# A change to a kernel

A Trainium2 kernel in Tile for eight cores. Each change is traced through the code before it is run; then its result is given, and at the end why.

## The inputs

From the reference program:

~~~python
kernel_name = 'mk_seq_preln_d1_jaxref_r8_b6d8a0'
~~~

The reference program's inputs, by name, type and shape, before any split over the cores:

~~~text
L0_attn_x: bfloat16 [16, 512, 128]
L0_attn_wq: bfloat16 [128, 128]
L0_attn_wk: bfloat16 [128, 128]
L0_attn_wv: bfloat16 [128, 128]
L0_attn_wo: bfloat16 [128, 128]
L0_ffn_wqkv: bfloat16 [2, 128, 1536]
L0_ffn_q_scale: bfloat16 [2, 64]
L0_ffn_k_scale: bfloat16 [2, 64]
L0_ffn_wo: bfloat16 [2, 512, 128]
L0_ffn_ln_g: bfloat16 [2, 128]
L0_ffn_ln_b: bfloat16 [2, 128]
L0_ffn_w1: bfloat16 [2, 128, 682]
L0_ffn_b1: bfloat16 [2, 682]
L0_ffn_w2: bfloat16 [2, 341, 128]
L0_ffn_b2: bfloat16 [2, 128]
~~~

## The kernel

This version passes the check below.

~~~python
import math
from contextlib import ExitStack
import numpy as np
import ml_dtypes
import concourse.tile as tile
from concourse import bass, mybir
BF = mybir.dt.bfloat16
F32 = mybir.dt.float32
I32 = mybir.dt.int32
ACTF = mybir.ActivationFunctionType
ALU = mybir.AluOpType
NB, S, D, HS = 2, 512, 128, 256
HID = 341
RG = [list(range(8))]
CH = ((0, 128), (128, 128), (256, 85))
def input_shard_spec():
    return {"L0_attn_x": (("core_a", "core_b", "hbm"), None, None)}
def _tables():
    bf = ml_dtypes.bfloat16
    c = {}
    c["ident"] = np.eye(128)
    c["cmat"] = np.eye(128) - 1.0 / 128
    c["inv128"] = np.full((128, 1), 1.0 / 128)
    sel = np.zeros((128, 2))
    sel[:64, 0] = 1
    sel[64:, 1] = 1
    c["sel"] = sel
    pos = np.arange(S)
    fr = 1.0 / 10000.0 ** (np.arange(0, 8, 2) / 8.0)
    ang = np.repeat(pos[:, None] * fr[None, :], 2, axis=-1)
    cos, sin = np.cos(ang).T, np.sin(ang).T
    kinds = {"q": "ABAB", "k": "AABB"}
    tabs = {}
    for nm, parts in kinds.items():
        perm = np.zeros((128, 4, 4, 4, 8))
        tab = np.zeros((4, 4, 8, S))
        for p, kind in enumerate(parts):
            for d in range(8):
                tab[:, p, d] = cos[d] if kind == "A" else sin[d]
                for g in range(4):
                    for j in range(4):
                        base = (4 * g + j) * 8
                        if kind == "A":
                            perm[base + d, g, j, p, d] = 1.0
                        elif d % 2 == 0:
                            perm[base + d + 1, g, j, p, d] = -1.0
                        else:
                            perm[base + d - 1, g, j, p, d] = 1.0
        c["perm" + nm] = perm.reshape(128, 512)
        tabs[nm] = tab.reshape(128, S)
    c["tabq"], c["tabk"] = tabs["q"], tabs["k"]
    half = np.arange(0, 64, 2)
    inv = 1.0 / 10000.0 ** (half / 64.0)
    f = pos[:, None] * inv[None, :]
    base = (half + 0.4 * 64) / (1.4 * 64)
    scale = base[None, :] ** ((pos - S // 2) / 32.0)[:, None]
    def dup(a):
        a = np.concatenate([a, a], axis=1).T
        return np.concatenate([a, a], axis=0)
    rot = np.zeros((128, 128))
    for h in range(2):
        for d in range(32):
            rot[h * 64 + d + 32, h * 64 + d] = -1.0
            rot[h * 64 + d, h * 64 + d + 32] = 1.0
    c["rot"] = rot
    esel = np.zeros((128, 8, 128))
    for i in range(8):
        for h in range(2):
            esel[2 * i + h, i, 64 * h:64 * h + 64] = 1
    c["esel"] = esel.reshape(128, -1)
    c["cq"], c["ck"] = dup(np.cos(f) * scale), dup(np.cos(f) / scale)
    c["sq"], c["sk"] = dup(np.sin(f) * scale), dup(np.sin(f) / scale)
    return {k: np.ascontiguousarray(v.astype(np.float32).astype(bf)) for k, v in c.items()}
def kernel(tc, ins, outs):
    nc = tc.nc
    out = outs[0]
    P = 128
    tabs = _tables()
    names = list(tabs)
    off = {}
    o = 0
    for n in names:
        off[n] = o
        o += tabs[n].shape[1]
    packed = np.concatenate([tabs[n] for n in names], axis=1)
    cst_d = nc.inline_tensor(packed, name="cst_pack")
    with ExitStack() as es:
        cp = es.enter_context(tc.sbuf_pool(name="consts", bufs=1))
        wk = es.enter_context(tc.sbuf_pool(name="work", bufs=2))
        fw = es.enter_context(tc.sbuf_pool(name="fw", bufs=2))
        a1p = es.enter_context(tc.sbuf_pool(name="a1p", bufs=2))
        sm = es.enter_context(tc.sbuf_pool(name="sm", bufs=4))
        ps_s = es.enter_context(tc.psum_pool(name="ps_s", bufs=2))
        ps_m = es.enter_context(tc.psum_pool(name="ps_m", bufs=3))
        ps_a = es.enter_context(tc.psum_pool(name="ps_a", bufs=1))
        def pm(shape=(P, 512), dt=F32):
            return ps_m.tile(list(shape), dt, name="pm", tag="pm")
        def psc(shape=(P, 2, 512)):
            return ps_s.tile(list(shape), F32, name="sc", tag="sc")
        x_sb = cp.tile([P, NB, 4, D], BF, name="x_sb")
        xin = ins["L0_attn_x"].rearrange("b (t p) d -> p b t d", p=P)
        C = {}
        grp = (("ident", "cmat", "inv128", "sel"), ("permq", "permk"), ("tabq", "tabk"), ("rot", "esel"), ("cq", "ck", "sq", "sk"))
        hold = (cp, fw, cp, cp, fw)
        def cload(eng, gi):
            a = off[grp[gi][0]]
            e = off[grp[gi][-1]] + tabs[grp[gi][-1]].shape[1]
            kw = {} if hold[gi] is cp else {"tag": "qkA", "bufs": 3}
            t = hold[gi].tile([P, e - a], BF, name=f"cst{gi}", **kw)
            for n in grp[gi]:
                C[n] = t[:, off[n] - a:off[n] - a + tabs[n].shape[1]]
            eng.dma_start(out=t[:], in_=cst_d[:, a:e])
            return t
        w1a = cp.tile([P, 4, D], BF, name="w1a")
        nc.sync.dma_start(out=x_sb[:, 0], in_=xin[:, 0])
        cload(nc.scalar, 0)
        for i, n in enumerate(("wq", "wk")):
            nc.sync.dma_start(out=w1a[:, i, :], in_=ins["L0_attn_" + n][:, :])
        cload(nc.scalar, 1)
        for i, n in enumerate(("wv", "wo")):
            nc.sync.dma_start(out=w1a[:, 2 + i, :], in_=ins["L0_attn_" + n][:, :])
        tab1 = cload(nc.scalar, 2)
        nc.sync.dma_start(out=x_sb[:, 1], in_=xin[:, 1])
        rows = cp.tile([20, P], BF, name="rows")
        nc.gpsimd.memset(rows[:], 0.0)
        for i, (n, a, e, c) in enumerate((("q_scale", 0, 64, 0), ("q_scale", 0, 64, 64), ("k_scale", 0, 64, 0), ("k_scale", 0, 64, 64),
                                          ("ln_g", 0, P, 0), ("ln_b", 0, P, 0))):
            k = (0, 0, 1, 1, 2, 3)[i]
            nc.sync.dma_start(out=rows[2 * k:2 * k + 2, c:c + e - a], in_=ins["L0_ffn_" + n][:, a:e])
        for part in range(2):
            for i, (a, n) in enumerate(CH):
                k = 4 + 3 * part + i
                nc.sync.dma_start(out=rows[2 * k:2 * k + 2, 0:n], in_=ins["L0_ffn_b1"][:, part * HID + a:part * HID + a + n])
        wqkv = cp.tile([P, 2, 1536], BF, name="wqkv")
        w1r = cp.tile([P, 2, 2 * HID], BF, name="w1r")
        wo2 = cp.tile([P, 2, 4, D], BF, name="wo2")
        w2 = cp.tile([P, 2, 3, D], BF, name="w2")
        nc.sync.dma_start(out=wqkv[:, 0], in_=ins["L0_ffn_wqkv"][0])
        cload(nc.sync, 3)
        cload(nc.sync, 4)
        nc.sync.dma_start(out=wo2[:].rearrange("p l g n -> p (l g) n"), in_=ins["L0_ffn_wo"].rearrange("l (g p) n -> p (l g) n", p=P))
        nc.sync.dma_start(out=w1r[:], in_=ins["L0_ffn_w1"].rearrange("l d n -> d l n"))
        nc.gpsimd.memset(w2[:, :, 2, :], 0.0)
        for l in range(2):
            nc.sync.dma_start(out=w2[:, l, 0:2, :], in_=ins["L0_ffn_w2"][l, 0:256, :].rearrange("(g p) n -> p g n", p=P))
        nc.sync.dma_start(out=w2[0:85, :, 2, :], in_=ins["L0_ffn_w2"][:, 256:341, :].rearrange("l p n -> p l n"))
        nc.sync.dma_start(out=w2[96:97, :, 2, :], in_=ins["L0_ffn_b2"][:, :].unsqueeze(0))
        nc.sync.dma_start(out=wqkv[:, 1], in_=ins["L0_ffn_wqkv"][1])
        one = cp.tile([1, 1], BF, name="one")
        nc.vector.memset(one[:], 1.0)
        eps5 = cp.tile([P, 1], F32, name="eps5")
        nc.vector.memset(eps5[:], 1e-5)
        x1T = [cp.tile([P, NB, HS], F32, name=f"x1T{h}") for h in range(2)]
        xfT = [cp.tile([P, NB, HS], F32, name=f"xfT{h}") for h in range(2)]
        kTs, vos, ves, rnTs = {}, {}, {}, {}
        for b in range(NB):
            rnTs[b] = cp.tile([P, HS], BF, name=f"rnT{b}")
            nc.gpsimd.memset(rnTs[b][:], 0.0)
            for l in range(2):
                kTs[b, l] = cp.tile([P, 4, 64 + S], BF, name=f"kT{b}{l}")
                nc.gpsimd.memset(kTs[b, l][:, :, 0:64], 0.0)
                vos[b, l] = cp.tile([P, 4, 8, 65], BF, name=f"vo{b}{l}")
                nc.gpsimd.memset(vos[b, l][:, :, :, 64:65], 1.0)
                ves[b, l] = cp.tile([P, 4, 8, 65], BF, name=f"ve{b}{l}")
                nc.gpsimd.memset(ves[b, l][0:64, 0, :, :], 0.0)
        hids = []
        for h in range(2):
            hid = cp.tile([P, 3, S], BF, name=f"hid{h}")
            nc.gpsimd.memset(hid[64:128, 2, :], 0.0)
            nc.gpsimd.memset(hid[96:97, 2, :], 1.0)
            hids.append(hid)
        carry = [cp.tile([P, NB, 1], BF, name=f"carry{s}") for s in range(4)]
        id32 = cp.tile([P, P], F32, name="id32")
        nc.gpsimd.tensor_copy(id32[:], C["ident"])
        wT = {}
        for i, n in enumerate(("q", "k")):
            pt = pm()
            nc.tensor.matmul(pt[:], lhsT=w1a[:, i, :], rhs=C["perm" + n], start=True, stop=True)
            wT[n] = cp.tile([P, 512], BF, name="wT" + n)
            nc.vector.tensor_copy(wT[n][:], pt[:])
        wvo = cp.tile([P, 2, D], BF, name="wvo")
        pt = pm((P, 2, D))
        for i in range(2):
            nc.tensor.matmul(pt[:, i, :], lhsT=w1a[:, 2 + i, :], rhs=C["ident"], start=True, stop=True)
        nc.vector.tensor_copy(wvo[:], pt[:])
        def group(*gens):
            gens = list(gens)
            while gens:
                for g in list(gens):
                    try:
                        next(g)
                    except StopIteration:
                        gens.remove(g)
        EXPSET = "natural_log_exp_and_others"
        def rsq(dst, src, eps, n):
            ln = sm.tile([P, n], F32, name="ln")
            nc.scalar.activation(ln[:], src, ACTF.Ln, bias=eps)
            nc.scalar.activation(dst, ln[:], ACTF.Exp, scale=-0.5)
        A1 = {}
        def proj1(b):
            xs = x_sb[:, b]
            st = sm.tile([P, 4, 6], F32, name="st")
            mv = sm.tile([P, 4, 2], F32, name="mv")
            for t in range(4):
                nc.vector.bn_stats(out=st[:, t, :], in_=xs[:, t, :])
            for t in range(4):
                nc.vector.bn_aggr(out=mv[:, t, :], in_=st[:, t, :])
            rs = sm.tile([P, 4], F32, name="rs")
            yield 2.5, 0.0
            rsq(rs[:], mv[:, :, 1], eps5[:], 4)
            xn = a1p.tile([P, 4, D], BF, name="xn")
            for t in range(4):
                nc.vector.tensor_scalar(xn[:, t, :], xs[:, t, :], mv[:, t, 0:1], rs[:, t:t + 1],
                                        op0=ALU.subtract, op1=ALU.mult)
            pt = pm(dt=BF)
            for t in range(4):
                nc.tensor.transpose(pt[:, t * P:(t + 1) * P], xn[:, t, :], C["ident"])
            xnT = a1p.tile([P, S], BF, name="xnT")
            nc.vector.tensor_copy(xnT[:], pt[:])
            v = cp.tile([P, 4, 16, 9], BF, name=f"v{b}")
            nc.gpsimd.memset(v[:, :, :, 8:9], 1.0)
            qk = cp.tile([P, 4, 2, S], BF, name=f"qk{b}")
            A1[b] = (qk, v)
            yield 0.5, 0.3
            def qkp(g):
                pt = psc()
                for i, n in enumerate(("q", "k")):
                    nc.tensor.matmul(pt[:, i, :], lhsT=wT[n][:, g * P:(g + 1) * P], rhs=xnT[:], start=True, stop=True)
                nc.vector.tensor_tensor(qk[:, g], pt[:], tab1[:].rearrange("p (a s) -> p a s", a=2),
                                        op=ALU.mult)
            qkp(0)
            pv = pm((P, 4, D))
            for t in range(4):
                nc.tensor.matmul(pv[:, t, :], lhsT=xnT[:, t * P:(t + 1) * P], rhs=wvo[:, 0, :], start=True, stop=True)
            nc.vector.tensor_copy(v[:, :, :, 0:8], pv[:].rearrange("p t (h d) -> p t h d", d=8))
            yield 0.2, 0.0
            for g in range(1, 4):
                qkp(g)
                yield 0.4, 0.0
        def attn1(b, h):
            qk, v = A1[b]
            av = ps_a.tile([P, 2, 16, 9], F32, name="av", tag="pa")
            units = (((0, 256), (1, 128)),) if h == 0 else (((0, 256), (1, 256)), ((2, 256), (3, 128)))
            def avs(g, js, where):
                for i, j in enumerate(js):
                    hd = 4 * g + j
                    for q2 in range(2):
                        qt = 2 * h + q2
                        for kt in range(qt + 1):
                            pr, pi, w = where[kt]
                            c0 = w - HS + q2 * P
                            nc.tensor.matmul(av[:, q2, hd, :], lhsT=pr[:, i, pi + c0:pi + c0 + P], rhs=v[:, kt, hd, :],
                                             start=(kt == 0), stop=(kt == qt))
            pend = []
            for g in range(4):
                for jp in range(2):
                    js = (2 * jp, 2 * jp + 1)
                    where = {}
                    for parts in units:
                        sc = psc()
                        tot = sum(w for _, w in parts)
                        pr = a1p.tile([P, 2, 512], BF, name="pr", bufs=5)
                        o = 0
                        offs = {}
                        for kt, w in parts:
                            for i, j in enumerate(js):
                                r = slice(32 * j, 32 * j + 32)
                                nc.tensor.matmul(sc[:, i, o:o + w], lhsT=qk[r, g, 1, kt * P:(kt + 1) * P],
                                                 rhs=qk[r, g, 0, (h + 1) * HS - w:(h + 1) * HS], start=True, stop=True)
                            where[kt] = (pr, o, w)
                            offs[kt] = o
                            o += w
                        nc.scalar.activation(pr[:, :, 0:tot], sc[:, :, 0:tot], ACTF.Exp, scale=1.0 / math.sqrt(8.0))
                        for kt, w in parts:
                            if kt >= 2 * h:
                                dg = pr[:, :, offs[kt]:offs[kt] + P]
                                nc.gpsimd.affine_select(out=dg, in_=dg, pattern=[[0, 2], [1, P]], compare_op=ALU.is_ge,
                                                        fill=0.0, base=0, channel_multiplier=-1)
                        yield 0.0, tot * 2 / 1200 + 0.05
                    pend.append((g, js, where))
                    if len(pend) > 1:
                        avs(*pend.pop(0))
            for p in pend:
                avs(*p)
            rl = sm.tile([P, 2, 16], F32, name="rl")
            merged = a1p.tile([P, 2, 16, 8], BF, name="merged")
            nc.vector.reciprocal(rl[:], av[:, :, :, 8])
            nc.vector.tensor_tensor(merged[:], av[:, :, :, 0:8], rl[:].unsqueeze(3).to_broadcast([P, 2, 16, 8]), op=ALU.mult)
            pt = pm((P, HS), BF)
            for t in range(2):
                nc.tensor.transpose(pt[:, t * P:(t + 1) * P], merged[:, t].rearrange("p h d -> p (h d)"), C["ident"])
            mT = a1p.tile([P, HS], BF, name="mT")
            nc.vector.tensor_copy(mT[:], pt[:])
            py = pm((P, HS))
            nc.tensor.matmul(py[:], lhsT=wvo[:, 1, :], rhs=mT[:], start=True, stop=False)
            for t in range(2):
                nc.tensor.matmul(py[:, t * P:(t + 1) * P], lhsT=x_sb[:, b, 2 * h + t, :], rhs=C["ident"], start=False, stop=(t == 1))
            nc.vector.tensor_copy(x1T[h][:, b, :], py[:])
            yield 3.5, 0.0
        def lnT(src, dst):
            hc = pm((P, NB, HS))
            nc.tensor.matmul(hc[:], lhsT=C["cmat"], rhs=src, start=True, stop=True)
            hs = wk.tile([P, S], BF, name="hs")
            yield 0.8, 0.0
            nc.scalar.activation(hs[:], hc[:].rearrange("p b t -> p (b t)"), ACTF.Square)
            vr = pm((P, 4))
            for t in range(4):
                nc.tensor.matmul(vr[:, t:t + 1], lhsT=hs[:, t * P:(t + 1) * P], rhs=C["inv128"], start=True, stop=True)
            rb4 = sm.tile([P, 4], BF, name="rb4")
            yield 0.6, 0.5
            rsq(rb4[:], vr[:], eps5[:], 4)
            pb = pm((P, 4, P))
            for t in range(4):
                nc.tensor.matmul(pb[:, t, :], lhsT=rb4[:, t:t + 1].to_broadcast([P, P]), rhs=C["ident"], start=True, stop=True)
            rb = wk.tile([P, NB, HS], BF, name="rbm")
            yield 0.6, 0.3
            last_act[0] = nc.scalar.copy(rb[:], pb[:].rearrange("p (b t) q -> p b (t q)", b=NB))
            nc.vector.tensor_tensor(dst, hc[:], rb[:], op=ALU.mult)
            yield 1.0, 0.5
        HT = {}
        last_act = [None]
        fins = {}
        def ln2(h):
            x1b = wk.tile([P, NB, HS], BF, name="x1b", tag="hn")
            nc.vector.tensor_copy(x1b[:], x1T[h][:])
            yield from lnT(x1b[:], xfT[h][:])
            HT[h, 0] = to_h(h, 0)
            yield 0.8, 0.0
        lw = [None, None]
        cols = cp.tile([P, 20], F32, name="cols")
        lbs = cp.tile([P, 2], BF, name="lbs")
        b1c = cp.tile([P, 2, 6], F32, name="b1c")
        def prep(l):
            w = {}
            if l == 0:
                pc = pm((P, 20), BF)
                nc.tensor.transpose(pc[:], rows[:], C["ident"][0:20, 0:20])
                nc.vector.tensor_copy(cols[:], pc[:])
                nc.vector.tensor_copy(lbs[:], pc[:, 6:8])
                yield 0.5, 0.0
            col = cols[:].rearrange("p (k l) -> p l k", l=2)[:, l, :]
            pb = pm((P, 6))
            for part in range(2):
                for i, (a, n) in enumerate(CH):
                    ci = part * 3 + i
                    cs = part * HID + a
                    nc.tensor.matmul(pb[0:n, ci:ci + 1], lhsT=w1r[:, l, cs:cs + n], rhs=lbs[:, l:l + 1], start=True, stop=True)
            for ci in range(6):
                n = CH[ci % 3][1]
                nc.vector.tensor_tensor(b1c[0:n, l, ci:ci + 1], pb[0:n, ci:ci + 1], col[0:n, 4 + ci:5 + ci], op=ALU.add)
            yield 0.5, 0.0
            w["w1"] = cp.tile([P, 2 * HID], BF, name=f"w1g{l}")
            nc.gpsimd.tensor_scalar(w["w1"][:], w1r[:, l, :], col[:, 2:3], None, op0=ALU.mult)
            w["c"] = cp.tile([P, 2, S], BF, name=f"tc{l}")
            w["s"] = cp.tile([P, 2, S], BF, name=f"ts{l}")
            for n in ("c", "s"):
                for i, m in enumerate(("q", "k")):
                    nc.vector.tensor_scalar(w[n][:, i, :], C[n + m], col[:, i:i + 1], None, op0=ALU.mult)
            lw[l] = w
            yield 0.5, 0.0
        def to_h(h, s):
            hT = wk.tile([P, NB, HS + 2], BF, name=f"hT{h}")
            if h == 0:
                nc.gpsimd.memset(hT[64:128, :, 0:1], 0.0)
            else:
                nc.gpsimd.tensor_copy(hT[64:128, :, 0:1], carry[s][64:128])
            nc.vector.tensor_copy(hT[64:128, :, 1:HS + 1], xfT[h][64:128])
            nc.vector.tensor_copy(hT[0:64, :, 0:HS], xfT[h][0:64])
            if h == 0:
                nc.gpsimd.tensor_copy(carry[s][64:128], hT[64:128, :, HS:HS + 1])
            return hT
        def attn2(b, h, l):
            w = lw[l]
            hT = HT[h, l][:, b, 0:HS]
            kT, vo, ve, rnT = kTs[b, l], vos[b, l], ves[b, l], rnTs[b]
            hsl = slice(h * HS, (h + 1) * HS)
            qkA = fw.tile([P, 2, 2, 2, HS], BF, name="qkA", bufs=3)
            tq = fw.tile([P, 2, 2, 2, HS], BF, name="tq", bufs=3)
            ss = pm((P, 2, 16))
            t1s, t2s = [], []
            for gp in range(2):
                pt = psc((P, 2, 2, HS))
                for a in range(2):
                    for j in range(2):
                        c0 = a * 512 + (2 * gp + j) * P
                        nc.tensor.matmul(pt[:, a, j, :], lhsT=wqkv[:, l, c0:c0 + P], rhs=hT, start=True, stop=True)
                nc.scalar.copy(qkA[:, gp], pt[:])
                sqt = tq[:, gp]
                nc.vector.tensor_tensor(sqt, qkA[:, gp], qkA[:, gp], op=ALU.mult)
                for a in range(2):
                    for j in range(2):
                        for t in range(2):
                            ci = 8 * a + 4 * gp + 2 * j
                            nc.tensor.matmul(ss[:, t, ci:ci + 2], lhsT=sqt[:, a, j, t * P:(t + 1) * P], rhs=C["sel"], start=True, stop=True)
                yield 0.0, 0.95
            yb = sm.tile([P, 32], BF, name="yb")
            lnt = sm.tile([P, 32], F32, name="lnt")
            nc.vector.tensor_scalar(lnt[:], ss[:].rearrange("p t c -> p (t c)"), 1e-24, None, op0=ALU.max)
            for gp in range(2):
                t1 = tq[:, gp]
                nc.vector.tensor_tensor(t1, qkA[:, gp], w["c"][:, :, hsl].unsqueeze(2).to_broadcast([P, 2, 2, HS]), op=ALU.mult)
                t1s.append(t1)
            yield 1.6, 0.0
            rsq(yb[:], lnt[:], 0.0, 32)
            pr_ = pm((16, HS), BF)
            for t in range(2):
                nc.tensor.transpose(pr_[:, t * P:(t + 1) * P], yb[:, 16 * t:16 * t + 16], C["ident"])
            nc.vector.tensor_copy(rnT[0:16, :], pr_[:])
            for gp in range(2):
                t2 = qkA[:, gp]
                nc.vector.tensor_tensor(t2, qkA[:, gp], w["s"][:, :, hsl].unsqueeze(2).to_broadcast([P, 2, 2, HS]), op=ALU.mult)
                t2s.append(t2)
            yield 0.7, 0.35
            pvs = []
            for t in range(2):
                pv = pm()
                nc.tensor.matmul(pv[:], lhsT=hT[:, t * P:(t + 1) * P], rhs=wqkv[:, l, 1024:1536], start=True, stop=True)
                nc.vector.tensor_copy(vo[:, 2 * h + t, :, 0:64], pv[:].rearrange("p (h d) -> p h d", d=64))
            t0 = 2 * h
            nc.sync.dma_start(out=ve[64:128, t0:t0 + 2], in_=vo[0:64, t0:t0 + 2])
            if h == 0:
                nc.sync.dma_start(out=ve[0:64, 1:3], in_=vo[64:128, 0:2])
            else:
                nc.sync.dma_start(out=ve[0:64, 3:4], in_=vo[64:128, 2:3])
            qT = fw.tile([P, 4, HS], BF, name="qT")
            for gp in range(2):
                pb = psc((P, 2, 2, HS))
                for a in range(2):
                    for j in range(2):
                        i = 4 * a + 2 * gp + j
                        nc.tensor.matmul(pb[:, a, j, :], lhsT=C["esel"][:, i * P:(i + 1) * P], rhs=rnT[:], start=True, stop=True)
                rb = fw.tile([P, 2, 2, HS], BF, name="rb")
                nc.scalar.copy(rb[:], pb[:])
                for a in range(2):
                    pq = pm((P, 2, HS))
                    nc.tensor.matmul(pq[:], lhsT=C["ident"], rhs=t1s[gp][:, a], start=True, stop=False)
                    nc.tensor.matmul(pq[:], lhsT=C["rot"], rhs=t2s[gp][:, a], start=False, stop=True)
                    dst = qT[:, 2 * gp:2 * gp + 2, :] if a == 0 else kT[:, 2 * gp:2 * gp + 2, 64 + h * HS:64 + (h + 1) * HS]
                    nc.vector.tensor_tensor(dst, pq[:], rb[:, a], op=ALU.mult)
                yield (0.0 if gp == 0 else 1.5), 0.95
            on = fw.tile([P, 2, 8, 64], BF, name="on")
            for gp in range(2):
                sc = psc((P, 2, 2, 4, 64))
                for j in range(2):
                    g = 2 * gp + j
                    for w4 in range(4):
                        wd = 4 * h + w4
                        for i in range(2):
                            r = slice(64 * i, 64 * i + 64)
                            nc.tensor.matmul(sc[:, i, j, w4, :], lhsT=kT[r, g, 64 * wd:64 * wd + 128],
                                             rhs=qT[r, g, 64 * w4:64 * w4 + 64], start=True, stop=True)
                p2 = fw.tile([P, 2, 2, 4, 64], BF, name="p2")
                nc.scalar.activation(p2[:], sc[:], ACTF.Exp, scale=8.0)
                pf = p2[:].rearrange("p i j w q -> p (i j w) q")
                nc.gpsimd.affine_select(out=pf[0:64], in_=pf[0:64], pattern=[[0, 16], [-1, 64]], compare_op=ALU.is_ge,
                                        fill=0.0, base=0, channel_multiplier=1)
                nc.gpsimd.affine_select(out=pf[64:128], in_=pf[64:128], pattern=[[0, 16], [1, 64]], compare_op=ALU.is_ge,
                                        fill=0.0, base=0, channel_multiplier=-1)
                yield 0.0, 0.95
                for m2 in range(2):
                    m = 2 * h + m2
                    po = pm((P, 4, 65))
                    for j in range(2):
                        for i in range(2):
                            for par in range(2):
                                vv = (vo if par else ve)[:, m, 4 * gp + 2 * j + i, :]
                                nc.tensor.matmul(po[64 * par:64 * par + 64, 2 * j + i, :], lhsT=p2[:, i, j, 2 * m2 + par, :], rhs=vv,
                                                 start=True, stop=True)
                    rl = sm.tile([P, 4], F32, name="rl2")
                    nc.vector.reciprocal(rl[:], po[:, :, 64])
                    nc.vector.tensor_tensor(on[:, m2, 4 * gp:4 * gp + 4, :], po[:, :, 0:64],
                                            rl[:].unsqueeze(2).to_broadcast([P, 4, 64]), op=ALU.mult)
            yield 3.5, 0.0
            oT = fw.tile([P, 4, HS], BF, name="oT")
            pt = pm((P, 4, HS), BF)
            for g in range(4):
                for t in range(2):
                    nc.tensor.transpose(pt[:, g, t * P:(t + 1) * P], on[:, t, 2 * g:2 * g + 2, :].rearrange("p h d -> p (h d)"), C["ident"])
            nc.vector.tensor_copy(oT[:], pt[:])
            py = pm((P, HS))
            for g in range(4):
                nc.tensor.matmul(py[:], lhsT=wo2[:, l, g, :], rhs=oT[:, g, :], start=(g == 0), stop=(g == 3))
            nc.vector.tensor_tensor(xfT[h][:, b, :], py[:], xfT[h][:, b, :], op=ALU.add)
            yield 2.0, 0.0
        def mlp(h, l):
            w = lw[l]
            hid = hids[h]
            hT = to_h(h, 2 * l + 1)
            yield 0.8, 0.0
            hn_ = wk.tile([P, NB, HS], BF, name="hn")
            yield from lnT(hT[:, :, 0:HS], hn_[:])
            hn = hn_[:].rearrange("p b t -> p (b t)")
            if l == 1:
                xx = cp.tile([P, NB, HS], F32, name=f"xx{h}")
                nc.gpsimd.tensor_tensor(xx[:], xfT[h][:], x1T[h][:], op=ALU.add)
            with tc.issue_after(last_act[0].ins):
                nc.scalar.preload_act_table_set("gelu_and_others")
            gls = []
            for i, (a, n) in enumerate(CH):
                pg = pm()
                nc.tensor.matmul(pg[0:n, :], lhsT=w["w1"][:, HID + a:HID + a + n], rhs=hn, start=True, stop=True)
                gl = wk.tile([P, S], BF, name="gl", bufs=3)
                ga = nc.scalar.activation(gl[0:n, :], pg[0:n, :], ACTF.Gelu, bias=b1c[0:n, l, 3 + i:4 + i])
                gls.append(gl)
            with tc.issue_after(ga.ins):
                nc.scalar.preload_act_table_set(EXPSET)
            for i, (a, n) in enumerate(CH):
                gl = gls[i]
                pa = pm()
                nc.tensor.matmul(pa[0:n, :], lhsT=w["w1"][:, a:a + n], rhs=hn, start=True, stop=True)
                nc.vector.scalar_tensor_tensor(hid[0:n, i, :], pa[0:n, :], b1c[0:n, l, i:i + 1], gl[0:n, :], op0=ALU.add, op1=ALU.mult)
            yield 1.5, 4.0
            if l == 0:
                py = pm((P, NB, HS))
                for i, k in enumerate((128, 128, 97)):
                    nc.tensor.matmul(py[:], lhsT=w2[0:k, l, i, :], rhs=hid[0:k, i, :], start=(i == 0), stop=(i == 2))
                nc.vector.tensor_tensor(xfT[h][:], py[:], xfT[h][:], op=ALU.add)
                HT[h, 1] = to_h(h, 2)
                yield 1.5, 0.0
            else:
                py = pm((P, NB, 2, D))
                for b in range(NB):
                    for t in range(2):
                        c0 = b * HS
                        for i, k in enumerate((128, 128, 97)):
                            nc.tensor.matmul(py[:, b, t, :], lhsT=hid[0:k, i, c0 + t:c0 + HS:2], rhs=w2[0:k, l, i, :], start=(i == 0), stop=False)
                        nc.tensor.matmul(py[:, b, t, :], lhsT=xx[:, b, t::2], rhs=id32[:], start=False, stop=True)
                fin = cp.tile([P, NB, 2, D], BF, name=f"fin{h}")
                nc.vector.tensor_copy(fin[:], py[:])
                fins[h] = fin
                yield 0.5, 0.0
        ev = [nc.dram_tensor(f"every{h}", [8, P, NB * 2 * D], BF) for h in range(2)]
        def send(cc, h, sem):
            cc.remote_dma_broadcast_einops(ev[h][:, :, :], fins[h][:].rearrange("p b t d -> p (b t d)"), remote_sem=sem, repeat="R p f -> S R p f")
        nc.scalar.preload_act_table_set(EXPSET)
        group(proj1(0))
        group(attn1(0, 0))
        group(proj1(1))
        group(attn1(1, 0))
        group(prep(0), prep(1))
        group(ln2(0))
        group(attn2(0, 0, 0), attn2(1, 0, 0))
        group(mlp(0, 0))
        group(attn1(0, 1))
        group(attn1(1, 1))
        group(ln2(1))
        group(attn2(0, 0, 1), attn2(1, 0, 1))
        group(attn2(0, 1, 0), attn2(1, 1, 0))
        group(mlp(0, 1))
        with tc.collective(replica_groups=RG, shared_outs=[e[:, :, :] for e in ev], sems=2) as cc:
            send(cc, 0, cc.sems[0])
            group(mlp(1, 0))
            group(attn2(0, 1, 1), attn2(1, 1, 1))
            group(mlp(1, 1))
            send(cc, 1, cc.sems[1])
            for h in range(2):
                cc.wait_inc(cc.sems[h], 16, acquire=[ev[h][:, :, :]])
        for h in range(2):
            for b in range(NB):
                nc.sync.dma_start(out=out.rearrange("(r b) (h p t) d -> h b r p (t d)", b=NB, h=2, t=2)[h, b],
                                  in_=ev[h].rearrange("r p (b f) -> b r p f", b=NB)[b])
~~~

## The check

Each version is built for the chip and then run in the instruction-level simulator with its race detector on. The run must end, and the outputs must be finite and agree with the reference within bounds. A version can fail by a data race, a semaphore race, a deadlock, NaN or inf, wrong values, a read of memory that it has not written, or a refusal by the build. The simulator fills memory that was never written with NaN and refuses most reads of bytes that still belong to an earlier tile. Tile gives a tile its slot at its first write; tiles of one tag take their slots in the order in which the code first writes them, while other ready work may be reordered; a deadlock over slots is found when the kernel is built. The race detector takes semaphore waits and drains, with what follows from them, as order. Queue order serves between TensorE's matmuls and transposes, except in the row-tile case below; on another engine it does not order a compute instruction's write after an earlier compute instruction's read, whatever the distance. It also counts as data races, when nothing orders them, two engines on one PSUM bank and 32-partition quadrant, reads included; two matmuls from different row tiles of one tiling mode into one bank and quadrant; and two Pool instructions in which different Q7 cores both read or both write the same 16 partitions, the cores being counted from each operand's start partition. A wait on an engine's compute instruction covers its earlier compute instructions. Most reads of SBUF or PSUM bytes last written under another tensor's name are refused, padding included.

## Change 1, to the kernel above

~~~diff
--- before.py
+++ after.py
@@ -91,12 +91,12 @@
         a1p = es.enter_context(tc.sbuf_pool(name="a1p", bufs=2))
         sm = es.enter_context(tc.sbuf_pool(name="sm", bufs=4))
         ps_s = es.enter_context(tc.psum_pool(name="ps_s", bufs=2))
-        ps_m = es.enter_context(tc.psum_pool(name="ps_m", bufs=3))
+        ps_m = es.enter_context(tc.psum_pool(name="ps_m", bufs=5))
         ps_a = es.enter_context(tc.psum_pool(name="ps_a", bufs=1))
         def pm(shape=(P, 512), dt=F32):
             return ps_m.tile(list(shape), dt, name="pm", tag="pm")
-        def psc(shape=(P, 2, 512)):
-            return ps_s.tile(list(shape), F32, name="sc", tag="sc")
+        def ps1(shape=(P, 512), dt=F32):
+            return ps_s.tile(list(shape), dt, name="sa", tag="sa")
         x_sb = cp.tile([P, NB, 4, D], BF, name="x_sb")
         xin = ins["L0_attn_x"].rearrange("b (t p) d -> p b t d", p=P)
         C = {}
@@ -174,12 +174,12 @@
         nc.gpsimd.tensor_copy(id32[:], C["ident"])
         wT = {}
         for i, n in enumerate(("q", "k")):
-            pt = pm()
+            pt = ps1()
             nc.tensor.matmul(pt[:], lhsT=w1a[:, i, :], rhs=C["perm" + n], start=True, stop=True)
             wT[n] = cp.tile([P, 512], BF, name="wT" + n)
             nc.vector.tensor_copy(wT[n][:], pt[:])
         wvo = cp.tile([P, 2, D], BF, name="wvo")
-        pt = pm((P, 2, D))
+        pt = ps1((P, 2, D))
         for i in range(2):
             nc.tensor.matmul(pt[:, i, :], lhsT=w1a[:, 2 + i, :], rhs=C["ident"], start=True, stop=True)
         nc.vector.tensor_copy(wvo[:], pt[:])
@@ -212,7 +212,7 @@
             for t in range(4):
                 nc.vector.tensor_scalar(xn[:, t, :], xs[:, t, :], mv[:, t, 0:1], rs[:, t:t + 1],
                                         op0=ALU.subtract, op1=ALU.mult)
-            pt = pm(dt=BF)
+            pt = ps1(dt=BF)
             for t in range(4):
                 nc.tensor.transpose(pt[:, t * P:(t + 1) * P], xn[:, t, :], C["ident"])
             xnT = a1p.tile([P, S], BF, name="xnT")
@@ -223,13 +223,12 @@
             A1[b] = (qk, v)
             yield 0.5, 0.3
             def qkp(g):
-                pt = psc()
                 for i, n in enumerate(("q", "k")):
-                    nc.tensor.matmul(pt[:, i, :], lhsT=wT[n][:, g * P:(g + 1) * P], rhs=xnT[:], start=True, stop=True)
-                nc.vector.tensor_tensor(qk[:, g], pt[:], tab1[:].rearrange("p (a s) -> p a s", a=2),
-                                        op=ALU.mult)
+                    pt = ps1()
+                    nc.tensor.matmul(pt[:], lhsT=wT[n][:, g * P:(g + 1) * P], rhs=xnT[:], start=True, stop=True)
+                    nc.vector.tensor_tensor(qk[:, g, i], pt[:], C["tab" + n], op=ALU.mult)
             qkp(0)
-            pv = pm((P, 4, D))
+            pv = ps1((P, 4, D))
             for t in range(4):
                 nc.tensor.matmul(pv[:, t, :], lhsT=xnT[:, t * P:(t + 1) * P], rhs=wvo[:, 0, :], start=True, stop=True)
             nc.vector.tensor_copy(v[:, :, :, 0:8], pv[:].rearrange("p t (h d) -> p t h d", d=8))
@@ -240,7 +239,7 @@
         def attn1(b, h):
             qk, v = A1[b]
             av = ps_a.tile([P, 2, 16, 9], F32, name="av", tag="pa")
-            units = (((0, 256), (1, 128)),) if h == 0 else (((0, 256), (1, 256)), ((2, 256), (3, 128)))
+            units = ((0, 256), (1, 128)) if h == 0 else ((0, 256), (1, 256), (2, 256), (3, 128))
             def avs(g, js, where):
                 for i, j in enumerate(js):
                     hd = 4 * g + j
@@ -256,42 +255,35 @@
                 for jp in range(2):
                     js = (2 * jp, 2 * jp + 1)
                     where = {}
-                    for parts in units:
-                        sc = psc()
-                        tot = sum(w for _, w in parts)
-                        pr = a1p.tile([P, 2, 512], BF, name="pr", bufs=5)
-                        o = 0
-                        offs = {}
-                        for kt, w in parts:
-                            for i, j in enumerate(js):
-                                r = slice(32 * j, 32 * j + 32)
-                                nc.tensor.matmul(sc[:, i, o:o + w], lhsT=qk[r, g, 1, kt * P:(kt + 1) * P],
-                                                 rhs=qk[r, g, 0, (h + 1) * HS - w:(h + 1) * HS], start=True, stop=True)
-                            where[kt] = (pr, o, w)
-                            offs[kt] = o
-                            o += w
-                        nc.scalar.activation(pr[:, :, 0:tot], sc[:, :, 0:tot], ACTF.Exp, scale=1.0 / math.sqrt(8.0))
-                        for kt, w in parts:
-                            if kt >= 2 * h:
-                                dg = pr[:, :, offs[kt]:offs[kt] + P]
-                                nc.gpsimd.affine_select(out=dg, in_=dg, pattern=[[0, 2], [1, P]], compare_op=ALU.is_ge,
-                                                        fill=0.0, base=0, channel_multiplier=-1)
-                        yield 0.0, tot * 2 / 1200 + 0.05
+                    for kt, w in units:
+                        sc = ps1((P, 2, HS))
+                        pr = a1p.tile([P, 2, HS], BF, name="pr", bufs=10)
+                        for i, j in enumerate(js):
+                            r = slice(32 * j, 32 * j + 32)
+                            nc.tensor.matmul(sc[:, i, 0:w], lhsT=qk[r, g, 1, kt * P:(kt + 1) * P],
+                                             rhs=qk[r, g, 0, (h + 1) * HS - w:(h + 1) * HS], start=True, stop=True)
+                        where[kt] = (pr, 0, w)
+                        nc.scalar.activation(pr[:, :, 0:w], sc[:, :, 0:w], ACTF.Exp, scale=1.0 / math.sqrt(8.0))
+                        if kt >= 2 * h:
+                            dg = pr[:, :, 0:P]
+                            nc.gpsimd.affine_select(out=dg, in_=dg, pattern=[[0, 2], [1, P]], compare_op=ALU.is_ge,
+                                                    fill=0.0, base=0, channel_multiplier=-1)
+                        yield
                     pend.append((g, js, where))
                     if len(pend) > 1:
                         avs(*pend.pop(0))
             for p in pend:
                 avs(*p)
-            rl = sm.tile([P, 2, 16], F32, name="rl")
+            rl = sm.tile([P, 2, 16], F32, name="rla")
             merged = a1p.tile([P, 2, 16, 8], BF, name="merged")
             nc.vector.reciprocal(rl[:], av[:, :, :, 8])
             nc.vector.tensor_tensor(merged[:], av[:, :, :, 0:8], rl[:].unsqueeze(3).to_broadcast([P, 2, 16, 8]), op=ALU.mult)
-            pt = pm((P, HS), BF)
+            pt = ps1((P, HS), BF)
             for t in range(2):
                 nc.tensor.transpose(pt[:, t * P:(t + 1) * P], merged[:, t].rearrange("p h d -> p (h d)"), C["ident"])
             mT = a1p.tile([P, HS], BF, name="mT")
             nc.vector.tensor_copy(mT[:], pt[:])
-            py = pm((P, HS))
+            py = ps1((P, HS))
             nc.tensor.matmul(py[:], lhsT=wvo[:, 1, :], rhs=mT[:], start=True, stop=False)
             for t in range(2):
                 nc.tensor.matmul(py[:, t * P:(t + 1) * P], lhsT=x_sb[:, b, 2 * h + t, :], rhs=C["ident"], start=False, stop=(t == 1))
@@ -321,7 +313,7 @@
         last_act = [None]
         fins = {}
         def ln2(h):
-            x1b = wk.tile([P, NB, HS], BF, name="x1b", tag="hn")
+            x1b = wk.tile([P, NB, HS], BF, name="x1b")
             nc.vector.tensor_copy(x1b[:], x1T[h][:])
             yield from lnT(x1b[:], xfT[h][:])
             HT[h, 0] = to_h(h, 0)
@@ -379,12 +371,12 @@
             ss = pm((P, 2, 16))
             t1s, t2s = [], []
             for gp in range(2):
-                pt = psc((P, 2, 2, HS))
                 for a in range(2):
+                    pt = pm((P, 2, HS))
                     for j in range(2):
                         c0 = a * 512 + (2 * gp + j) * P
-                        nc.tensor.matmul(pt[:, a, j, :], lhsT=wqkv[:, l, c0:c0 + P], rhs=hT, start=True, stop=True)
-                nc.scalar.copy(qkA[:, gp], pt[:])
+                        nc.tensor.matmul(pt[:, j, :], lhsT=wqkv[:, l, c0:c0 + P], rhs=hT, start=True, stop=True)
+                    nc.scalar.copy(qkA[:, gp, a], pt[:])
                 sqt = tq[:, gp]
                 nc.vector.tensor_tensor(sqt, qkA[:, gp], qkA[:, gp], op=ALU.mult)
                 for a in range(2):
@@ -424,14 +416,13 @@
                 nc.sync.dma_start(out=ve[0:64, 3:4], in_=vo[64:128, 2:3])
             qT = fw.tile([P, 4, HS], BF, name="qT")
             for gp in range(2):
-                pb = psc((P, 2, 2, HS))
+                rb = fw.tile([P, 2, 2, HS], BF, name="rb")
                 for a in range(2):
+                    pb = pm((P, 2, HS))
                     for j in range(2):
                         i = 4 * a + 2 * gp + j
-                        nc.tensor.matmul(pb[:, a, j, :], lhsT=C["esel"][:, i * P:(i + 1) * P], rhs=rnT[:], start=True, stop=True)
-                rb = fw.tile([P, 2, 2, HS], BF, name="rb")
-                nc.scalar.copy(rb[:], pb[:])
-                for a in range(2):
+                        nc.tensor.matmul(pb[:, j, :], lhsT=C["esel"][:, i * P:(i + 1) * P], rhs=rnT[:], start=True, stop=True)
+                    nc.scalar.copy(rb[:, a], pb[:])
                     pq = pm((P, 2, HS))
                     nc.tensor.matmul(pq[:], lhsT=C["ident"], rhs=t1s[gp][:, a], start=True, stop=False)
                     nc.tensor.matmul(pq[:], lhsT=C["rot"], rhs=t2s[gp][:, a], start=False, stop=True)
@@ -440,17 +431,17 @@
                 yield (0.0 if gp == 0 else 1.5), 0.95
             on = fw.tile([P, 2, 8, 64], BF, name="on")
             for gp in range(2):
-                sc = psc((P, 2, 2, 4, 64))
+                p2 = fw.tile([P, 2, 2, 4, 64], BF, name="p2")
                 for j in range(2):
+                    sc = pm((P, 2, 4, 64))
                     g = 2 * gp + j
                     for w4 in range(4):
                         wd = 4 * h + w4
                         for i in range(2):
                             r = slice(64 * i, 64 * i + 64)
-                            nc.tensor.matmul(sc[:, i, j, w4, :], lhsT=kT[r, g, 64 * wd:64 * wd + 128],
+                            nc.tensor.matmul(sc[:, i, w4, :], lhsT=kT[r, g, 64 * wd:64 * wd + 128],
                                              rhs=qT[r, g, 64 * w4:64 * w4 + 64], start=True, stop=True)
-                p2 = fw.tile([P, 2, 2, 4, 64], BF, name="p2")
-                nc.scalar.activation(p2[:], sc[:], ACTF.Exp, scale=8.0)
+                    nc.scalar.activation(p2[:, j], sc[:], ACTF.Exp, scale=8.0)
                 pf = p2[:].rearrange("p i j w q -> p (i j w) q")
                 nc.gpsimd.affine_select(out=pf[0:64], in_=pf[0:64], pattern=[[0, 16], [-1, 64]], compare_op=ALU.is_ge,
                                         fill=0.0, base=0, channel_multiplier=1)
@@ -464,7 +455,7 @@
                         for i in range(2):
                             for par in range(2):
                                 vv = (vo if par else ve)[:, m, 4 * gp + 2 * j + i, :]
-                                nc.tensor.matmul(po[64 * par:64 * par + 64, 2 * j + i, :], lhsT=p2[:, i, j, 2 * m2 + par, :], rhs=vv,
+                                nc.tensor.matmul(po[64 * par:64 * par + 64, 2 * j + i, :], lhsT=p2[:, j, i, 2 * m2 + par, :], rhs=vv,
                                                  start=True, stop=True)
                     rl = sm.tile([P, 4], F32, name="rl2")
                     nc.vector.reciprocal(rl[:], po[:, :, 64])
@@ -544,8 +535,7 @@
         group(attn1(0, 1))
         group(attn1(1, 1))
         group(ln2(1))
-        group(attn2(0, 0, 1), attn2(1, 0, 1))
-        group(attn2(0, 1, 0), attn2(1, 1, 0))
+        group(attn2(0, 0, 1), attn2(1, 0, 1), attn2(0, 1, 0), attn2(1, 1, 0))
         group(mlp(0, 1))
         with tc.collective(replica_groups=RG, shared_outs=[e[:, :, :] for e in ev], sems=2) as cc:
             send(cc, 0, cc.sems[0])
~~~

### Trace

1. The diff, hunk by hunk.
 - PSUM pools: `ps_m` goes from 3 to 5 slots; `psc` (tag "sc", two-bank tiles) is replaced by `ps1` (tag "sa", pool `ps_s`, 2 slots).
 - Weight products `wT`, `wvo`: `pm` becomes `ps1`.
 - `proj1`: the transposes, `qkp` and `pv` use `ps1`; `qkp` takes one bank per q or k and multiplies by `C["tab" + n]`.
 - `attn1`: units are flat, `sc = ps1((P, 2, HS))`, `pr` is [P, 2, 256] with `bufs=10`, `rl` is renamed `rla`, `pt` and `py` move to `ps1`, and the yield is bare.
 - `ln2`: `x1b` loses tag "hn" and gets its own.
 - `attn2`: projections, `pb` and `sc` use one-bank `pm` tiles; `p2` is indexed `[j, i]`.
 - Schedule: `attn2(0,0,1)`, `attn2(1,0,1)`, `attn2(0,1,0)`, `attn2(1,1,0)` go into one `group`.

2. PSUM space. A `ps1` tile of [P, 512] F32 is 2048 bytes, one bank; [P, 2, HS] F32 is also 2048. The "sa" tag takes 2 banks, "pm" 5, and "pa" (2·16·9·4 = 1152 bytes) 1. The sum is 8. Before, it was 2·2 + 3 + 1 = 8. It fits.

3. SBUF space. `pr` was 5·2048 = 10240 bytes and is now 10·1024 = 10240. `x1b` adds 2·1024 = 2048. The rough total of all pools is about 197 KiB, against roughly 208 KiB usable, so growth of 2 KiB does not overflow it.

4. `proj1`. `C["tabq"]` and `C["tabk"]` are slices of the "cst2" tile written by `cload(nc.scalar, 2)`, each [P, 512]. `qk[:, g, i]` is [P, 512] too. Slot i = 0 is q and i = 1 is k, as `attn1` reads them. One PSUM input, one SBUF input: legal for the vector engine. Closed.

5. `attn1` indices. For h = 0, kt = 1, w = 128, q2 = 1: c0 = 128 − 256 + 128 = 0, inside `pr`. For kt = 0, w = 256, q2 = 1: c0 = 128. For h = 1, kt = 3, w = 128, q2 = 1: c0 = 0. The diagonal block starts at 0 of each tile, as `dg = pr[:, :, 0:P]` has it. At most two (g, jp) sets are pending, 8 `pr` tiles against 10. Indices close.

6. `attn1` banks. Do two row tiles meet in one bank? `sc[:, i, 0:w]` for i = 0 and 1 starts at bytes 0 and 1024 of one bank, while `r = slice(32 * j, 32 * j + 32)` puts the first at rows 0 and the second at rows 32 (jp = 0), or 64 and 96 (jp = 1). Before, `sc` was [P, 2, 512], so i = 1 was 2048 bytes on, in another bank. Both write all four quadrants. The Trainium skill's PSUM page says different row tiles may not access one bank at the same time, and that software must keep them apart. Queue order does not serve across row tiles, and no wait sits between the two matmuls. That is a data race in any run that reaches the simulator.

7. `attn2` scores. `sc = pm((P, 2, 4, 64))`: i = 0 at byte 0 and i = 1 at byte 1024 of one bank, from rows 0–63 and 64–127 through `r = slice(64 * i, 64 * i + 64)`. Formerly the i stride was 2·4·64·4 = 2048 bytes. The same race appears here.
 The value layout itself is consistent: `p2[:, j]` receives [i, w4, q], and the reader is `p2[:, j, i, 2 * m2 + par, :]`. The masks are the same for all 16 blocks, so swapping i and j is harmless to them.

8. The two-generator groups under 5 `pm` slots. `ss` is first written in segment 1 and lives until `lnt` in segment 3. Two `ss` tiles leave three slots for the short-lived `pt` tiles. `qkA` and `tq` need 2 of 3 slots; the constant tables in tag "qkA" have been read for the last time by `prep`. Does the first such group stick? Each `pt` is freed by its `nc.scalar.copy`, so it moves on.

9. The four-generator group: call them g1 to g4. `group` runs segment 1 of each before segment 2 of any. In segment 1 the code's first writes on "pm" are: g1 pt, pt, ss; g2 pt, pt, ss; g3 pt, pt, ss; g4 pt, pt, ss. Then comes g1's segment 2 `pt`.
 On tag "qkA" (`bufs=3`) the first writes are the copies of g1, g2, g3, g4, and `tq` (`bufs=3`) has the same order.

10. Can g4 get its `qkA`? g1, g2 and g3 hold the three slots. g1's tile is released only after its last reader, the matmul on `t2s[gp]` in segments 5 and 6, and it also needs segment 2's `nc.scalar.copy(qkA[:, gp, a], pt[:])` with gp = 1. So g4's copy must wait for one of g1, g2 or g3 to run on past segment 2.

11. Can g1 run ahead of g4, since other ready work may be reordered? Its segment 2 `pt` is tag "pm", and it follows g4's `ss` in first-write order. g4's `ss` is written by a matmul reading `sqt`, which is computed from g4's `qkA`, which has no slot. g1's `pt` therefore waits on g4's `ss`, that on g4's `qkA`, and that on the release of g1's, g2's or g3's `qkA`. All three are stuck behind the same `pt` order.
 The slot count agrees: three live `ss` tiles plus g4's two uncopied `pt` tiles fill all 5 "pm" slots. The cycle is closed on every schedule, and a slot deadlock is found at build.

12. A further fault in the same group: `rnT = rnTs[b]` is shared by g1 and g3 (b = 0) and by g2 and g4 (b = 1). Segment 4 of g1 writes `rnT[0:16, :]`, segment 4 of g3 overwrites it, and only then does segment 5 of g1 read it in the `esel` matmuls. g1 would use g3's norms, with dependencies in that order, giving wrong finite values. `kTs`, `vos` and `ves` are keyed by (b, l) and differ between g1 and g3. `HT[0,1]` and `HT[1,0]` were both made earlier.

13. `x1b` with its own tag is written by `tensor_copy` before `lnT` reads it, and `rla` is written by `reciprocal` before its read. Both close.

14. Weighing: the slot cycle of steps 10 and 11 holds for every order and is met when the kernel is built, before any simulation. The row-tile bank conflicts of steps 6 and 7 would come first in a run, and the `rnT` overwrite would give wrong values after that. The forecast is a deadlock, in the merged `group` of four `attn2` generators with three `qkA` slots.

Verdict before the run: it deadlocks (chance of passing: 2 in 100).

### Result

The version deadlocked.

~~~text
concourse.bass_interp.DeadlockException: Deadlock detected!
Tile hT1_2796 (needed by I-2797, InstTensorCopy from kernel.py::358) is waiting for a slot of tag 'hT1' (without tag= or offset=, a tile's tag is its name) of pool 'work' (bufs=2); all of that tag's slots are held by hT1_1839, hT1_2742.
Tile qkA_1903 (needed by I-1909, InstTensorCopy from kernel.py::379) is waiting for a slot of tag 'qkA' (without tag= or offset=, a tile's tag is its name) of pool 'fw' (bufs=3); all of that tag's slots are held by qkA_1843, qkA_1863, qkA_1883.
If the tiles on a line above must be live at the same time, raise bufs= for their tag or give some of them another tag.
Core 0, ins I-1914, InstTensorTensor from kernel.py::381 deadlocked waiting for instruction I-1909, InstTensorCopy from kernel.py::379 to complete in instruction I-1914
Core 0, ins I-1914, InstTensorTensor from kernel.py::381 deadlocked waiting for instruction I-1913, InstTensorCopy from kernel.py::379 to complete in instruction I-1914
Core 0, ins I-1915, InstMatmult from kernel.py::386 deadlocked waiting for instruction I-1914, InstTensorTensor from kernel.py::381 to complete in instruction I-1915
Core 0, ins I-1916, InstMatmult from kernel.py::386 deadlocked waiting for instruction I-1914, InstTensorTensor from kernel.py::381 to complete in instruction I-1916
Core 0, ins I-1916, InstMatmult from kernel.py::386 deadlocked waiting for instruction I-1915, InstMatmult from kernel.py::386 to start in instruction I-1916
Core 0, ins I-1917, InstMatmult from kernel.py::386 deadlocked waiting for instruction I-1915, InstMatmult from kernel.py::386 to start in instruction I-1917
Core 0, ins I-1918, InstMatmult from kernel.py::386 deadlocked waiting for
~~~

## Trying a fix

Steps 10 and 11 found it: `qkA_1843`, `qkA_1863` and `qkA_1883` are g1 to g3, and `qkA_1903` is g4's. The waiting `hT1_2796` likely only follows. Splitting the group also cures step 12; steps 6 and 7 need one bank per row tile.

~~~diff
--- before.py
+++ after.py
@@ -257,12 +257,12 @@
                     where = {}
                     for kt, w in units:
-                        sc = ps1((P, 2, HS))
                         pr = a1p.tile([P, 2, HS], BF, name="pr", bufs=10)
                         for i, j in enumerate(js):
+                            sc = ps1((P, HS))
                             r = slice(32 * j, 32 * j + 32)
-                            nc.tensor.matmul(sc[:, i, 0:w], lhsT=qk[r, g, 1, kt * P:(kt + 1) * P],
+                            nc.tensor.matmul(sc[:, 0:w], lhsT=qk[r, g, 1, kt * P:(kt + 1) * P],
                                              rhs=qk[r, g, 0, (h + 1) * HS - w:(h + 1) * HS], start=True, stop=True)
+                            nc.scalar.activation(pr[:, i, 0:w], sc[:, 0:w], ACTF.Exp, scale=1.0 / math.sqrt(8.0))
                         where[kt] = (pr, 0, w)
-                        nc.scalar.activation(pr[:, :, 0:w], sc[:, :, 0:w], ACTF.Exp, scale=1.0 / math.sqrt(8.0))
                         if kt >= 2 * h:
                             dg = pr[:, :, 0:P]
@@ -433,14 +433,14 @@
             for gp in range(2):
                 p2 = fw.tile([P, 2, 2, 4, 64], BF, name="p2")
-                for j in range(2):
+                for i in range(2):
                     sc = pm((P, 2, 4, 64))
-                    g = 2 * gp + j
-                    for w4 in range(4):
-                        wd = 4 * h + w4
-                        for i in range(2):
-                            r = slice(64 * i, 64 * i + 64)
-                            nc.tensor.matmul(sc[:, i, w4, :], lhsT=kT[r, g, 64 * wd:64 * wd + 128],
+                    r = slice(64 * i, 64 * i + 64)
+                    for j in range(2):
+                        g = 2 * gp + j
+                        for w4 in range(4):
+                            wd = 4 * h + w4
+                            nc.tensor.matmul(sc[:, j, w4, :], lhsT=kT[r, g, 64 * wd:64 * wd + 128],
                                              rhs=qT[r, g, 64 * w4:64 * w4 + 64], start=True, stop=True)
-                    nc.scalar.activation(p2[:, j], sc[:], ACTF.Exp, scale=8.0)
+                    nc.scalar.activation(p2[:, i], sc[:], ACTF.Exp, scale=8.0)
                 pf = p2[:].rearrange("p i j w q -> p (i j w) q")
                 nc.gpsimd.affine_select(out=pf[0:64], in_=pf[0:64], pattern=[[0, 16], [-1, 64]], compare_op=ALU.is_ge,
@@ -456,5 +456,5 @@
                             for par in range(2):
                                 vv = (vo if par else ve)[:, m, 4 * gp + 2 * j + i, :]
-                                nc.tensor.matmul(po[64 * par:64 * par + 64, 2 * j + i, :], lhsT=p2[:, j, i, 2 * m2 + par, :], rhs=vv,
+                                nc.tensor.matmul(po[64 * par:64 * par + 64, 2 * j + i, :], lhsT=p2[:, i, j, 2 * m2 + par, :], rhs=vv,
                                                  start=True, stop=True)
                     rl = sm.tile([P, 4], F32, name="rl2")
@@ -536,5 +536,6 @@
         group(attn1(1, 1))
         group(ln2(1))
-        group(attn2(0, 0, 1), attn2(1, 0, 1), attn2(0, 1, 0), attn2(1, 1, 0))
+        group(attn2(0, 0, 1), attn2(1, 0, 1))
+        group(attn2(0, 1, 0), attn2(1, 1, 0))
         group(mlp(0, 1))
         with tc.collective(replica_groups=RG, shared_outs=[e[:, :, :] for e in ev], sems=2) as cc:
~~~

Two generators at a time need two of three `qkA` slots and two of two `qT` and `on` slots, and `rnT` is read before the next pair rewrites it. Each score tile now sees one row tile, and reuse of its bank waits for the activation. PSUM stays at 8 banks and SBUF does not grow. The remaining risk is a race or slot order that the deadlock hid. Chance of passing: 85 in 100.

The patched version passed the check.

The run confirms that the split cures the deadlock; the patched version was not run on a chip. It gives up the merged group of four and the interleaving it set out. If all four held their `qkA` and `tq` tiles at once, these two tags would need a fourth slot each, 8 KiB for the two, which takes the printed tiles from about 202 KiB to about 210 KiB, over the roughly 208 KiB usable. The score-tile hunks and the order of `rnT` had no run of their own, so none is proven alone.

## Why change 1 failed

The rule printed with the check decides: a tile gets its slot at its first write, and tiles of one tag are first written in code order. A slot comes free only after its tile's last access. Before the change, two groups of two generators had at most two `qkA` tiles live at once in code order, and the second group's code followed the last reads of the first.

On a chip. The build stops while the instructions are being ordered, so no program exists and nothing reaches a chip.

The trace in hindsight. The forecast was right. Steps 9 to 11 decided it and hold: the fourth `qkA` has no slot, and three `ss` plus two `pt` make five `pm` slots. Step 3's "about 197 KiB" is too low and comes with no sum; the printed tiles, padded to 32 bytes, come to about 202 KiB, which is still under 208 KiB. Of the faults forecast, the failing run shows only the slot deadlock. The row-tile bank conflicts of steps 6 and 7 were not reached; the patched version lacks them, with one score tile per `i`. The `rnT` overwrite of step 12 was not reached either; in the patched version the first pair's reads of `rnT` come before the second pair's writes in code order.

To carry over. When generators that share tags are merged into one round-robin group, count the tiles live at once per tag against `bufs`, across every pool they hold together. Then check buffers keyed by fewer indices than the merged calls differ in, such as `rnTs[b]`.
